# A change to a kernel

A Trainium2 kernel in raw Bass. Each change is traced through the code before it is run; then its result is given, and at the end why.

## The inputs

From the reference program:

~~~python
kernel_name = 'mk_sandwich_d1_jaxref_r8_15763e'
_drawn_inputs = setup_inputs
def setup_inputs(seed: int=0):
    np.random.seed(seed)
    _w = jnp.asarray
    def _L0_attn_setup():
        import jax, jax.numpy as jnp
        import numpy as np
        import math
        B, S, D = (4, 256, 128)
        H = 16
        HD = D // H
        DL = 32
        LAMBDA_DECAY = 0.01
        key = jax.random.key(seed)
        ks = jax.random.split(key, 8)
        sc = lambda fan_in: 1.0 / math.sqrt(fan_in)
        return {'x': jax.random.normal(ks[0], (B, S, D), dtype=jnp.float32), 'W_q': jax.random.normal(ks[1], (D, D), dtype=jnp.float32) * sc(D), 'W_k': jax.random.normal(ks[2], (D, D), dtype=jnp.float32) * sc(D), 'W_v': jax.random.normal(ks[3], (D, D), dtype=jnp.float32) * sc(D), 'W_o': jax.random.normal(ks[4], (D, D), dtype=jnp.float32) * sc(D), 'W_down_kv': jax.random.normal(ks[5], (D, DL), dtype=jnp.float32) * sc(D), 'W_up_k': jax.random.normal(ks[6], (DL, D), dtype=jnp.float32) * sc(DL), 'W_up_v': jax.random.normal(ks[7], (DL, D), dtype=jnp.float32) * sc(DL)}
    _L0_attn_in = _L0_attn_setup()
    def _L0_ffn_setup():
        import jax, jax.numpy as jnp
        import numpy as np
        DIM = 128
        HIDDEN = 384
        SCALE = 1.0 / 127.0
        def _dequant(w_int, dtype):
            return w_int.astype(dtype) * jnp.asarray(SCALE, dtype)
        key = jax.random.key(seed)
        k_x, k_g, k_u, k_d = jax.random.split(key, 4)
        x = jax.random.normal(k_x, (4, 256, DIM), dtype=jnp.float32)
        w_gate = jax.random.randint(k_g, (HIDDEN, DIM), -127, 128, dtype=jnp.int32)
        w_up = jax.random.randint(k_u, (HIDDEN, DIM), -127, 128, dtype=jnp.int32)
        w_down = jax.random.randint(k_d, (DIM, HIDDEN), -127, 128, dtype=jnp.int32)
        return {'x': x, 'w_gate': w_gate, 'w_up': w_up, 'w_down': w_down}
    _L0_ffn_in = _L0_ffn_setup()
    _d = {'L0_attn_x': _L0_attn_in['x'], 'L0_attn_W_q': _L0_attn_in['W_q'], 'L0_attn_W_k': _L0_attn_in['W_k'], 'L0_attn_W_v': _L0_attn_in['W_v'], 'L0_attn_W_o': _L0_attn_in['W_o'], 'L0_attn_W_down_kv': _L0_attn_in['W_down_kv'], 'L0_attn_W_up_k': _L0_attn_in['W_up_k'], 'L0_attn_W_up_v': _L0_attn_in['W_up_v'], 'L0_ffn_w_gate': _L0_ffn_in['w_gate'], 'L0_ffn_w_up': _L0_ffn_in['w_up'], 'L0_ffn_w_down': _L0_ffn_in['w_down']}
    _x0 = _d['L0_attn_x']
    _d['L0_attn_x'] = jax.random.normal(jax.random.fold_in(jax.random.key(seed), 1), (8, 512, 128), dtype=_x0.dtype)
    del _x0
    return _d
def setup_inputs(seed=0):
    import zlib
    import numpy as np
    out = dict(_drawn_inputs(seed))
    spreads = {}
    factors = {}
    for name, (base, spread) in spreads.items():
        noise = np.random.default_rng([zlib.crc32(name.encode()), seed]).standard_normal(out[name].shape)
        drawn = base * np.exp(spread * noise) if base else spread * noise
        out[name] = jnp.asarray(drawn.astype(out[name].dtype))
    for name, factor in factors.items():
        out[name] = (out[name] * factor).astype(out[name].dtype)
    return out
~~~

## The kernel

This version passes the check below. Parts that the changes do not touch are left out, as marked.

~~~python
from contextlib import ExitStack
import concourse.bass as bass
from concourse import mybir
F32 = mybir.dt.float32
BF16 = mybir.dt.bfloat16
I32 = mybir.dt.int32
ALU = mybir.AluOpType
ACT = mybir.ActivationFunctionType
B, S, D = 8, 512, 128
H, HD, DL = 16, 8, 32
HID = 384
P = 128
T = S // P
J = HID // P
HG = 4
NG = H // HG
SLOTS = 2 * T * NG
GS = SLOTS // NG
DECAY = 0.01
SCORE_SCALE = 1.0 / float(D) ** 0.5
DEQUANT = 1.0 / 127.0
EPS = 1e-5
Q_PART = (0, 0, 0, 1, 1, 2)
K_PART = (0, 1, 2, 0, 1, 0)
ROWS = HD * len(Q_PART)
MAX_ROW = 2 * ROWS
ALL_ROWS = MAX_ROW + 3
TWO_ONES = 0x3F803F80
QA, QB, KA, KB = range(4)
PRE = ((0, "xT", 0), (1, "q", 0), (3, "k", 0), (7, "v", 0), (27.5, "maxT", 4))
ATT = ((3.5, "maxT", 1), (11.5, "maxT", 2), (19.5, "maxT", 3), (9, "oT", 0), (18, "oT", 1), (26, "oT", 2))
POST = ((2, "oT", 3), (4, "aT", 0), (5, "y", 0), (13, "x1T", 0), (14, "gate", 0), (15, "gate", 1), (17, "up", 0),
        (19, "gate", 2), (21, "up", 1), (23, "up", 2),
        (24, "down", 0), (25, "down", 1), (27, "down", 2), (29, "down", 3))
LEAD = 12
MAX_TILES = 2
def started(n):
    return max(n, 0) if isinstance(n, int) else n
def runs(p):
    if not isinstance(p, int):
        return True, True, True
    return 0 <= p + 1 < B, 0 <= p < B, p >= 1
def normalises(p):
    return not isinstance(p, int) or p + 2 < B
def jobs(p):
    pre, att, post = runs(p)
    return sorted(((PRE if pre else ()) + (ATT if att else ()) + (POST if post else ())), key=lambda job: job[0])
def jobs_of(p, n):
    return [(kind, i) for slot, kind, i in jobs(p) if slot == n]
def job_number(p, kind, i=0):
    def whole(n):
        return min(n, B) if isinstance(n, int) else n
    before = len(PRE) * whole(p + 1) + len(ATT) * started(p) + len(POST) * started(p - 1)
    return before + [(k, m) for _, k, m in jobs(p)].index((kind, i)) + 1
def max_tiles(p, n):
    g, first = (n + LEAD) // GS, (n + LEAD) % GS * MAX_TILES
    pre, att, _ = runs(p)
# ... lines 58 to 60 left out
def wait(eng, sem, n):
    if isinstance(n, int) and n <= 0:
        return
    eng.wait_ge(sem, n)
def sandwich(nc, x, w_q, w_k, w_v, w_o, w_dkv, w_uk, w_uv, w_gate, w_up, w_down, out):
    with ExitStack() as ctx:
        def sb(name, shape, dt=F32):
            return ctx.enter_context(nc.sbuf_tensor(name, shape, dt))
        def psum(name, shape):
            return ctx.enter_context(nc.psum_tensor(name, shape, F32))
        def sem(name):
            return ctx.enter_context(nc.semaphore(name))
        spill = nc.dram_tensor("qk_parts", (4, 3, P, S), BF16, kind="Internal").ap()
        score = psum("score", [P, 2, 2, S])
        rowscore = psum("rowscore", [P, 2, S])
        o_acc = psum("o_acc", [P, S])
        work = psum("work", [P, S])
        q_op = [sb(f"q_op{i}", [P, H, S], BF16) for i in range(2)]
        ka_op = [sb(f"ka_op{i}", [P, H, S], BF16) for i in range(2)]
        kb_op = [sb(f"kb_op{i}", [P, H, S], BF16) for i in range(2)]
        v_op = [sb(f"v_op{i}", [P, T, H, 32]) for i in range(2)]
        probs = sb("probs", [P, 4, 2, S])
        forms = sb("forms", [P, 4, S])
        parts = sb("parts", [P, 3, 4, S], BF16)
        qk = sb("qk", [P, 2, S])
        x_in = sb("x_in", [P, T, D])
        x_res = sb("x_res", [P, T, D])
        xn = sb("xn", [P, T, D])
# ... lines 89 to 91 left out
        yn = sb("yn", [P, T, D])
        x1 = sb("x1", [P, T, D])
        x1n, x1n_t = x_res, xn_t
# ... lines 95 to 97 left out
        hid = sb("hid", [P, J, S])
# ... lines 99 to 106 left out
        mean_off = [sb(f"mean_off{i}", [P, T]) for i in range(4)]
        ident = sb("ident", [P, P])
        minus_half = sb("minus_half", [P, T])
        grow = sb("grow", [P, 3, S])
        fix_row = sb("fix_row", [P, S + (T - 1) * P])
        fix_key = sb("fix_key", [P, P])
        wq_sb = sb("wq_sb", [P, D])
        wq_raw = attn[:, 0, :]
        wo_sb = sb("wo_sb", [P, D])
        wkv = sb("wkv", [P, 2, D])
        wd_sb = sb("wd_sb", [P, DL])
        wup = sb("wup", [DL, 2, D])
        wkv_sum_t = sb("wkv_sum_t", [P, D])
        lat_t = sb("lat_t", [DL, D])
        wkv_full = sb("wkv_full", [P, 2, D])
        w_int = xn[:, 0:J, :].bitcast(I32), x1n[:, 0:J, :].bitcast(I32), yn[:, 0:J, :].bitcast(I32)
        w_raw = forms[:, 0:3, 0:HID]
        wffn = sb("wffn", [P, 3, J, P])
        x_tiles = x.rearrange("b (t p) d -> b p t d", p=P)
        out_tiles = out.rearrange("b (t p) d -> b p t d", p=P)
        x_loaded, xres_loaded, stored = sem("x_loaded"), sem("xres_loaded"), sem("stored")
        w_loaded, spilled, operands_in, max_in = sem("w_loaded"), sem("spilled"), sem("operands_in"), sem("max_in")
        const_ready, exp_ready, grow_ready = sem("const_ready"), sem("exp_ready"), sem("grow_ready")
        dequantised, sum_ready = sem("dequantised"), sem("sum_ready")
        fold_done, fold_copied = sem("fold_done"), sem("fold_copied")
        turned, turned_copied = sem("turned"), sem("turned_copied")
        op_ones, v_zeroed, v_set = sem("op_ones"), sem("v_zeroed"), sem("v_set")
        job_done, job_read = sem("job_done"), sem("job_read")
        form_ready, part1_ready, rest1_ready = sem("form_ready"), sem("part1_ready"), sem("rest1_ready")
        part2_ready, part3_ready = sem("part2_ready"), sem("part3_ready")
# ... lines 137 to 145 left out
        score_ready, fixed, shifted = sem("score_ready"), sem("fixed"), sem("shifted")
        exp_done, pv_done, o_copied = sem("exp_done"), sem("pv_done"), sem("o_copied")
        den_ready = sem("den_ready")
        passed = {e: sem(f"passed_{e}") for e in ("sp", "dve", "pool")}
        def wait_alone(eng, name, awaited, n):
            if isinstance(n, int):
                wait(eng, awaited, n)
            else:
                eng.wait_ge(awaited, n).then_inc(passed[name], 1)
        DMAS_IN = 4 * 3
        block = ctx.enter_context(nc.Block())
        def over_phases(phase):
            def engine(eng):
                for p in (-2, -1, 0, 1):
                    phase(eng, p, p % 2)
                with eng.Fori(0, (B - 4) // 2) as i:
                    phase(eng, i * 2 + 2, 0)
                    phase(eng, i * 2 + 3, 1)
                for p in (B - 2, B - 1, B):
                    phase(eng, p, p % 2)
            return engine
        def batch_of(dram, b):
            return dram[bass.ds(b, 1)].rearrange("a p t d -> p (a t) d")
        def sync_phase(sp, p, par):
            pre, att, post = runs(p)
            j = p + 1
            nxt = 1 - par
            def maxima_in(gg):
                op, g = (q_op[par] if gg < NG else q_op[nxt]), gg % NG
                wait_alone(sp, "sp", neg3_ready, NG * p + gg + 1)
                for c in range(3):
                    sp.dma_start(op[MAX_ROW + c:MAX_ROW + c + 1, g * HG:(g + 1) * HG, :]
                                 .rearrange("p h (q t) -> p (h q) t", q=T), neg_max[:, c, :]).then_inc(max_in, 16)
            if post:
                wait_alone(sp, "sp", job_done, job_number(p - 1, "x1T") if not isinstance(p, int) or p > 1 else 0)
                sp.dma_start(x_res[:], batch_of(x_tiles, p - 1)).then_inc(xres_loaded, 16)
            if normalises(p):
                wait_alone(sp, "sp", normed[0], 2 * (j + 1))
                sp.dma_start(x_in[:], batch_of(x_tiles, j + 1)).then_inc(x_loaded, 16)
            if pre:
                wait_alone(sp, "sp", operands_in, 16 * DMAS_IN * j)
            if att:
                maxima_in(1)
            if pre:
                for half in range(2):
                    wait_alone(sp, "sp", part3_ready, 2 * j + half + 1)
                    for form in (2 * half, 2 * half + 1):
                        sp.dma_start(spill[form].rearrange("c p t -> p c t"), parts[:, :, form, :]).then_inc(spilled, 16)
            if att:
                maxima_in(2)
            if pre:
                wait_alone(sp, "sp", shifted, SLOTS * (j - 1))
                wait_alone(sp, "sp", op_ones, 2)
                wait_alone(sp, "sp", spilled, 64 * (j + 1))
                for form in range(4):
                    op = (q_op, q_op, ka_op, kb_op)[form][nxt]
                    row = ROWS if form in (QB, KB) else 0
                    for n in (3, 2, 1):
                        if form in (KA, KB):
                            src = spill[form, 0:n].rearrange("c (d h) t -> (c d) (h t)", d=HD)
                        else:
                            src = spill[form, 3 - n:4 - n].rearrange("c (d h) t -> c d (h t)", d=HD) \
                                .broadcast_to([n, HD, H * S])
                        sp.dma_start(op[row:row + n * HD].rearrange("p h t -> p (h t)"), src).then_inc(operands_in, 16)
                        row += n * HD
            if att:
                maxima_in(3)
            if pre:
                maxima_in(4)
        @block.sync
        def _(sp):
            for dst, src in ((wkv[:, 0, :], w_k), (wkv[:, 1, :], w_v), (wd_sb[:], w_dkv), (wup[:, 0, :], w_uk),
                             (wup[:, 1, :], w_uv), (wq_raw, w_q), (wo_sb[:], w_o),
                             (w_int[0], w_gate.rearrange("(j p) d -> p j d", p=P)),
                             (w_int[1], w_up.rearrange("(j p) d -> p j d", p=P)),
                             (w_int[2], w_down.rearrange("d (j p) -> d j p", p=P))):
                sp.dma_start(dst, src).then_inc(w_loaded, 16)
            over_phases(sync_phase)(sp)
            sp.wait_ge(stored, 16 * B)
            sp.wait_ge(spilled, 16 * 4 * B)
        def pe_phase(pe, p, par):
            pre, att, post = runs(p)
# ... lines 228 to 248 left out
            def shift(n):
                g, kt, pair = n // GS, n % GS // 2, n % 2
                pe.wait_ge(fixed, SLOTS * p + n + 1)
                keys = slice(P * kt, P * kt + P)
                for i in range(2):
                    h = g * HG + 2 * pair + i
                    mm = pe.matmul(score[:, n % 2, i, keys], ka_op[par][MAX_ROW:ALL_ROWS, h, keys],
                                   q_op[par][MAX_ROW:ALL_ROWS, h, keys], start=False, stop=True, skip_group_check=True)
                mm.then_inc(shifted, 1)
# ... lines 258 to 276 left out
            def weighted_last():
                if not post:
                    return
                pe.wait_ge(exp_done, SLOTS * p)
                for i in range(HG):
                    mm = pe.matmul(o_acc[32 * i:32 * i + 32, :], v_op[nxt][:, T - 1, H - HG + i, :],
                                   probs[:, (SLOTS - 2 + i // 2) % 4, i % 2, :], start=False, stop=True)
                mm.then_inc(pv_done, 1)
            def turn(src):
                for t in range(T):
                    mm = pe.transpose(work[:, P * t:P * t + P], src(t), ident[:])
                return mm
            def job(kind, i):
                wait(pe, job_read, job_number(p, kind, i) - 1)
                if kind == "xT":
                    pe.wait_ge(normed[0], 2 * (j + 1))
                    mm = turn(lambda t: xn[:, t, :])
                elif kind in "qk":
                    w = wq_sb[:] if kind == "q" else wkv_full[:, 0, :]
                    mm = pe.matmul(work[:], w, xn_t[:], start=True, stop=True)
                elif kind == "v":
                    for t in range(T):
                        mm = pe.matmul(work[:, P * t:P * t + P], xn_t[:, P * t:P * t + P], wkv_full[:, 1, :],
                                       start=True, stop=True)
                elif kind == "maxT":
                    pe.wait_ge(rowscore_used, HG * T * (NG * p + i + 1))
                    mm = pe.transpose(work[0:HG * T, 0:P], row_max[:, i % 2, :], ident[:])
                elif kind == "oT":
                    pe.wait_ge(o_copied, NG * (p - 1 if i == 3 else p) + i + 1)
                    mm = turn(lambda t: o_sb[:, P * t:P * t + P])
                elif kind == "aT":
                    mm = turn(lambda t: attn[:, t, :])
                elif kind == "y":
                    for t in range(T):
                        mm = pe.matmul(work[:, P * t:P * t + P], attn_t[:, P * t:P * t + P], wo_sb[:],
                                       start=True, stop=True)
                elif kind == "x1T":
                    pe.wait_ge(normed[2], 2 * p)
                    mm = turn(lambda t: x1n[:, t, :])
                elif kind in ("gate", "up"):
                    mm = pe.matmul(work[:], wffn[:, 0 if kind == "gate" else 1, i, :], x1n_t[:], start=True, stop=True)
                else:
                    for k in range(J):
                        mm = pe.matmul(work[:, 0:P], hid[:, k, P * i:P * i + P], wffn[:, 2, k, :],
                                       start=k == 0, stop=k == J - 1)
                mm.then_inc(job_done, 1)
            if att:
                scores(0)
            row_scores(0)
            for n in range(SLOTS):
# ... lines 327 to 329 left out
                    shift(n)
                for kind, i in jobs_of(p, n):
                    job(kind, i)
                if n == 0:
                    weighted_last()
                elif att and n % 2 == 0:
                    weighted(n - 2)
# ... lines 337 to 339 left out
                    job(kind, i)
        @block.tensor
        def _(pe):
            pe.wait_ge(const_ready, 1)
            pe.wait_ge(sum_ready, 1)
            pe.transpose(score[:, 0, 0, 0:D], wkv[:, 0, :], ident[:]).then_inc(fold_done, 1)
            pe.wait_ge(fold_copied, 1)
            pe.matmul(score[0:DL, 0, 1, 0:D], wd_sb[:], wkv_sum_t[:], start=True, stop=True).then_inc(fold_done, 1)
            pe.wait_ge(fold_copied, 2)
            for i in range(2):
                mm = pe.matmul(score[:, 0, 0, D * i:D * i + D], lat_t[:], wup[:, i, :], start=True, stop=True)
            mm.then_inc(fold_done, 1)
            for m in range(3):
                pe.wait_ge(dequantised, m + 1)
                for k in range(J):
                    mm = pe.transpose(score[:, 1, m % 2, P * k:P * k + P] if m < 2 else o_acc[:, P * k:P * k + P],
                                      w_raw[:, m, P * k:P * k + P], ident[:])
                mm.then_inc(turned, 1)
            pe.wait_ge(fold_copied, 3)
            pe.wait_ge(turned_copied, 3)
            over_phases(pe_phase)(pe)
        def act_phase(act, p, par):
            pre, att, post = runs(p)
            j, nxt = p + 1, 1 - par
            def norm_apply(src, dst, which, b, half):
                if half == 0:
                    act.wait_ge(scales_ready[which], b + 1)
                for t in (2 * half, 2 * half + 1):
                    ins = nc.scalar.activation(dst[:, t, :], src[:, t, :], ACT.Identity,
                                               scale=rstd[which][:, t:t + 1], bias=mean_off[which][:, t:t + 1])
                ins.then_inc(normed[which], 1)
# ... lines 371 to 375 left out
            def second_part(half):
                f = slice(2 * half, 2 * half + 2)
                act.wait_ge(rest1_ready, 2 * j + half + 1)
                nc.scalar.copy(parts[:, 1, f, :], forms[:, f, :]).then_inc(part2_ready, 1)
            for n in range(SLOTS):
# ... lines 381 to 390 left out
                for kind, i in jobs_of(p, n):
# ... lines 392 to 394 left out
                    if kind == "xT":
                        nc.scalar.copy(xn_t[:], work[:]).then_inc(job_read, 1)
                    elif kind in ("q", "k"):
                        nc.scalar.copy(qk[:, 0 if kind == "q" else 1, :], work[:]).then_inc(job_read, 1)
                    elif kind == "v":
                        wait(act, pv_done, SLOTS // 2 * (j - 1))
                        act.wait_ge(v_set, 2)
                        nc.scalar.copy(v_op[nxt][:, :, :, 0:HD],
                                       work[:].rearrange("p (t h d) -> p t h d", t=T, h=H)).then_inc(job_read, 1)
                    elif kind == "aT":
                        nc.scalar.copy(attn_t, work[:]).then_inc(job_read, 1)
                    elif kind == "y":
                        wait(act, out_ready, p - 1)
# ... lines 408 to 424 left out
                        second_part(0)
                    elif n == 9:
                        second_part(1)
                if normalises(p):
                    if n in (14, 16):
                        norm_apply(x_in, xn, 0, j + 1, (n - 14) // 2)
                if post:
# ... lines 432 to 437 left out
                        norm_apply(yn, yn, 3, p - 1, 1)
        @block.scalar
        def _(act):
            act.wait_ge(exp_ready, 3)
            nc.scalar.activation(grow[:, 0, :], grow[:, 0, :], ACT.Exp, scale=-DECAY)
            nc.scalar.activation(grow[:, 2, :], grow[:, 2, :], ACT.Exp, scale=-DECAY)
            nc.scalar.activation(grow[:, 1, :], grow[:, 1, :], ACT.Exp, scale=DECAY)
            nc.scalar.activation(fix_row[:], fix_row[:], ACT.Exp, scale=2 * DECAY)
            nc.scalar.activation(fix_key[:], fix_key[:], ACT.Exp, scale=2 * DECAY).then_inc(grow_ready, 1)
            act.wait_ge(fold_done, 1)
            nc.scalar.copy(wkv_sum_t[:], score[:, 0, 0, 0:D]).then_inc(fold_copied, 1)
            act.wait_ge(fold_done, 2)
            nc.scalar.copy(lat_t[:], score[0:DL, 0, 1, 0:D]).then_inc(fold_copied, 1)
            act.wait_ge(w_loaded, 16 * 10)
            nc.scalar.copy(wq_sb[:].rearrange("p (d h) -> p h d", h=H), wq_raw.rearrange("p (h d) -> p h d", h=H))
            act.wait_ge(fold_done, 3)
            nc.scalar.copy(wkv_full[:, 0, :].rearrange("p (d h) -> p h d", h=H),
                           score[:, 0, 0, 0:D].rearrange("p (h d) -> p h d", h=H))
            nc.scalar.copy(wkv_full[:, 1, :], score[:, 0, 0, D:2 * D]).then_inc(fold_copied, 1)
            for m in range(3):
                act.wait_ge(turned, m + 1)
                src = score[:, 1, m, 0:HID] if m < 2 else o_acc[:, 0:HID]
                nc.scalar.copy(wffn[:, m], src.rearrange("p (j q) -> p j q", j=J)).then_inc(turned_copied, 1)
            over_phases(act_phase)(act)
        def dve_phase(dve, p, par):
            pre, att, post = runs(p)
            j = p + 1
            def norm_sums(src, which, tiles=range(T)):
                for t in tiles:
                    ins = nc.vector.bn_stats(stats[which][:, t, :], src[:, t, :])
                if t == T - 1:
                    ins.then_inc(ln_step[which], 1)
# ... lines 470 to 478 left out
            def fix(n):
                kt = n % GS // 2
                dve.wait_ge(score_ready, SLOTS * p + n + 1)
                block_ = score[:, n % 2, :, P * kt:P * kt + P]
                nc.vector.tensor_tensor(block_, block_, fix_key[:, None, :].broadcast_to([P, 2, P]),
                                        ALU.mult).then_inc(fixed, 1)
# ... lines 485 to 500 left out
            def split_maxima(n):
                for kind, i in jobs_of(p, n - .5):
                    mg = NG * p + i
                    raw = work[0:HG * T, 0:P]
                    dve.wait_ge(job_done, job_number(p, kind, i))
                    wait(dve, max_in, 48 * mg)
                    nc.vector.tensor_scalar(neg_max[:, 0, :], raw, -1.0, None, ALU.mult).then_inc(neg1_ready, 1)
                    dve.wait_ge(neg1_ready, mg + 1)
                    nc.vector.scalar_tensor_tensor(out=max_rest[:], in0=raw, scalar=-1.0, in1=neg_max[:, 0, :],
                                                   op0=ALU.mult, op1=ALU.subtract).then_inc(job_read, 1)
            for n in range(SLOTS):
                if att:
                    fix(n)
                if jobs_of(p, n):
                    split_maxima(n)
                maximum(n, 0)
                if not jobs_of(p, n):
                    split_maxima(n)
                if post and n == 6:
                    dve.wait_ge(job_read, job_number(p, "y"))
                    norm_sums(yn, 1)
                if normalises(p) and n == 8:
# ... lines 523 to 537 left out
                for kind, i in jobs_of(p, n):
# ... lines 539 to 542 left out
                    elif kind == "up":
                        dve.wait_ge(silu_ready, J * (p - 1) + i + 1)
                        dve.wait_ge(job_done, number)
                        nc.vector.tensor_tensor(hid[:, i, :], th[:, i % 2], work[:], ALU.mult).then_inc(job_read, 1)
        @block.vector
        def _(dve):
            dve.wait_ge(w_loaded, 16 * 10)
            nc.vector.tensor_tensor(wkv[:, 0, :], wkv[:, 0, :], wkv[:, 1, :], ALU.add).then_inc(sum_ready, 1)
            for m in range(3):
                nc.vector.tensor_scalar(w_raw[:, m, :].rearrange("p (j d) -> p j d", j=J), w_int[m], DEQUANT,
                                        0.5 if m == 2 else 1.0, ALU.mult, ALU.mult).then_inc(dequantised, 1)
            dve.wait_ge(const_ready, 3)
            nc.vector.tensor_scalar(fix_row[:], fix_row[:], 0.0, None, ALU.min).then_inc(exp_ready, 1)
            nc.vector.tensor_scalar(fix_key[:], fix_key[:], 0.0, None, ALU.min).then_inc(exp_ready, 1)
            for i in range(2):
                nc.vector.memset(ka_op[i][0:MAX_ROW].rearrange("p h t -> p (h t)").bitcast(F32), 0.0)
                nc.vector.memset(kb_op[i][0:MAX_ROW].rearrange("p h t -> p (h t)").bitcast(F32), 0.0)
                for op in (ka_op, kb_op):
                    ins = nc.vector.memset(op[i][MAX_ROW:ALL_ROWS].rearrange("p h t -> p (h t)").bitcast(I32), TWO_ONES)
                ins.then_inc(op_ones, 1)
            dve.wait_ge(grow_ready, 1)
            over_phases(dve_phase)(dve)
        def pool_phase(pool, p, par):
            pre, att, post = runs(p)
            j = p + 1
            def form(half):
                f = slice(2 * half, 2 * half + 2)
                pool.wait_ge(job_read, job_number(p, "k" if half else "q"))
                wait(pool, part3_ready, 2 * j)
                nc.gpsimd.tensor_tensor(forms[:, f, :], qk[:, half:half + 1, :].broadcast_to([P, 2, S]),
                                        grow[:, half and 1 or 0:(half and 1 or 0) + 2, :],
                                        ALU.mult).then_inc(form_ready, 1)
            def rest(half):
                f = slice(2 * half, 2 * half + 2)
                pool.wait_ge(part1_ready, 2 * j + half + 1)
                nc.gpsimd.tensor_tensor(forms[:, f, :], forms[:, f, :], parts[:, 0, f, :],
                                        ALU.subtract).then_inc(rest1_ready, 1)
            def third_part(half):
                f = slice(2 * half, 2 * half + 2)
                pool.wait_ge(part2_ready, 2 * j + half + 1)
                nc.gpsimd.tensor_tensor(parts[:, 2, f, :], forms[:, f, :], parts[:, 1, f, :],
                                        ALU.subtract).then_inc(part3_ready, 1)
            def inverse_root(which, b):
                pool.wait_ge(ln_step[which], 3 * b + 3)
                nc.gpsimd.tensor_tensor(rstd[which][:], rstd[which][:], minus_half[:], ALU.pow).then_inc(root_ready[which], 1)
                pool.wait_ge(root_ready[which], b + 1)
                nc.gpsimd.tensor_tensor(mean_off[which][:], mean_off[which][:], rstd[which][:],
                                        ALU.mult).then_inc(scales_ready[which], 1)
            for n in range(SLOTS):
# ... lines 592 to 598 left out
                for kind, i in jobs_of(p, n - 1):
                    if kind == "gate":
                        pool.wait_ge(tanh_ready, J * (p - 1) + i + 1)
                        nc.gpsimd.tensor_tensor(th[:, i % 2], th[:, i % 2], gates[:, i % 2], ALU.mult).then_inc(product_ready, 1)
                        pool.wait_ge(product_ready, J * (p - 1) + i + 1)
                        nc.gpsimd.tensor_tensor(th[:, i % 2], th[:, i % 2], gates[:, i % 2], ALU.add).then_inc(silu_ready, 1)
                if pre and n == 2:
                    form(0)
                if pre and n == 4:
                    form(1)
                if pre and n == 5:
                    rest(0)
                if post and n == 6:
                    inverse_root(1, p - 1)
                if pre and n == 7:
                    rest(1)
                if post and n == 8:
                    pool.wait_ge(xres_loaded, 16 * p)
                    pool.wait_ge(normed[1], 2 * p)
                    wait(pool, stored, 16 * (p - 1))
                    nc.gpsimd.tensor_tensor(x1[:], yn[:], x_res[:], ALU.add).then_inc(x1_ready, 1)
                if pre and n == 9:
                    third_part(0)
                if post and n == 9:
                    inverse_root(2, p - 1)
                if pre and n == 10:
                    third_part(1)
                if normalises(p) and n == 11:
                    inverse_root(0, j + 1)
                if post and n == 30:
# ... lines 629 to 635 left out
        def _(pool):
            nc.gpsimd.memset(minus_half[:], -0.5)
            nc.gpsimd.memset(ident[:], 0.0).then_inc(v_zeroed, 1)
            pool.wait_ge(v_zeroed, 1)
            nc.gpsimd.affine_select(out=ident[:], in_=ident[:], compare_op=ALU.not_equal, fill=1.0, base=0,
                                    pattern=[[-1, P]], channel_multiplier=1).then_inc(const_ready, 1)
            nc.gpsimd.iota(fix_row[:], pattern=[[-1, S + (T - 1) * P]], base=(T - 1) * P, channel_multiplier=1,
                           allow_small_or_imprecise_dtypes=True).then_inc(const_ready, 1)
            nc.gpsimd.iota(fix_key[:], pattern=[[1, P]], base=0, channel_multiplier=-1,
                           allow_small_or_imprecise_dtypes=True).then_inc(const_ready, 1)
            nc.gpsimd.iota(grow[:], pattern=[[0, 3], [1, S]], base=-(S // 2), channel_multiplier=0,
                           allow_small_or_imprecise_dtypes=True).then_inc(exp_ready, 1)
            for i in range(2):
                nc.gpsimd.memset(v_op[i][:], 0.0).then_inc(v_zeroed, 1)
                pool.wait_ge(v_zeroed, i + 2)
                nc.gpsimd.memset(v_op[i][:, :, :, HD:HD + 1], 1.0).then_inc(v_set, 1)
            pool.wait_ge(grow_ready, 1)
            pool.wait_ge(turned, 3)
            over_phases(pool_phase)(pool)
INPUTS = ("L0_attn_x", "L0_attn_W_q", "L0_attn_W_k", "L0_attn_W_v", "L0_attn_W_o", "L0_attn_W_down_kv",
          "L0_attn_W_up_k", "L0_attn_W_up_v", "L0_ffn_w_gate", "L0_ffn_w_up", "L0_ffn_w_down")
def kernel(**inputs):
# ... lines 658 to 662 left out
    for name in INPUTS:
        a = np.ascontiguousarray(inputs[name])
        arrays[name] = a
        args.append(nc.dram_tensor(name, a.shape, mybir.dt.from_np(a.dtype), kind="ExternalInput").ap())
    out = nc.dram_tensor("out", (B, S, D), F32, kind="ExternalOutput").ap()
# ... lines 668 to 671 left out
~~~

## The check

Each version is built for the chip and then run in the instruction-level simulator with its race detector on. The run must end, and the outputs must be finite and agree with the reference within bounds. A version can fail by a data race, a semaphore race, a deadlock, NaN or inf, wrong values, a read of memory that it has not written, or a refusal by the build. The simulator fills memory that was never written with NaN and refuses most reads of bytes that still belong to an earlier tile.

## Change 1, to the kernel above

~~~diff
--- before.py
+++ after.py
@@ -32,6 +32,7 @@
 POST = ((2, "oT", 3), (4, "aT", 0), (5, "y", 0), (13, "x1T", 0), (14, "gate", 0), (15, "gate", 1), (17, "up", 0),
         (19, "gate", 2), (21, "up", 1), (23, "up", 2),
         (24, "down", 0), (25, "down", 1), (27, "down", 2), (29, "down", 3))
+SPLIT_STEPS = ((("form", 0), 2), (("form", 1), 4), (("rest", 0), 5), (("rest", 1), 7), (("third", 0), 9), (("third", 1), 10))
 LEAD = 12
 MAX_TILES = 2
 def started(n):
@@ -107,6 +108,7 @@
         mean_off = [sb(f"mean_off{i}", [P, T]) for i in range(4)]
         ident = sb("ident", [P, P])
         minus_half = sb("minus_half", [P, T])
+        ones = sb("ones", [3, S], BF16)
         grow = sb("grow", [P, 3, S])
         fix_row = sb("fix_row", [P, S + (T - 1) * P])
         fix_key = sb("fix_key", [P, P])
@@ -119,18 +121,21 @@
         wkv_sum_t = sb("wkv_sum_t", [P, D])
         lat_t = sb("lat_t", [DL, D])
         wkv_full = sb("wkv_full", [P, 2, D])
-        w_int = xn[:, 0:J, :].bitcast(I32), x1n[:, 0:J, :].bitcast(I32), yn[:, 0:J, :].bitcast(I32)
-        w_raw = forms[:, 0:3, 0:HID]
+        w_int = x1[:, 0:J, :].bitcast(I32), x1n[:, 0:J, :].bitcast(I32), yn[:, 0:J, :].bitcast(I32)
+        w_raw = hid[:, :, 0:HID]
         wffn = sb("wffn", [P, 3, J, P])
         x_tiles = x.rearrange("b (t p) d -> b p t d", p=P)
         out_tiles = out.rearrange("b (t p) d -> b p t d", p=P)
         x_loaded, xres_loaded, stored = sem("x_loaded"), sem("xres_loaded"), sem("stored")
+        kv_loaded = sem("kv_loaded")
         w_loaded, spilled, operands_in, max_in = sem("w_loaded"), sem("spilled"), sem("operands_in"), sem("max_in")
-        const_ready, exp_ready, grow_ready = sem("const_ready"), sem("exp_ready"), sem("grow_ready")
+        ident_ready, ages_ready, distances_ready = sem("ident_ready"), sem("ages_ready"), sem("distances_ready")
+        grow_ready, distances_cut, fix_ready = sem("grow_ready"), sem("distances_cut"), sem("fix_ready")
         dequantised, sum_ready = sem("dequantised"), sem("sum_ready")
         fold_done, fold_copied = sem("fold_done"), sem("fold_copied")
         turned, turned_copied = sem("turned"), sem("turned_copied")
-        op_ones, v_zeroed, v_set = sem("op_ones"), sem("v_zeroed"), sem("v_set")
+        ones_set, op_ones, v_zeroed, v_set = sem("ones_set"), sem("op_ones"), sem("v_zeroed"), sem("v_set")
+        op_zeroed = [sem(f"op_zeroed{i}") for i in range(2)]
         job_done, job_read = sem("job_done"), sem("job_read")
         form_ready, part1_ready, rest1_ready = sem("form_ready"), sem("part1_ready"), sem("rest1_ready")
         part2_ready, part3_ready = sem("part2_ready"), sem("part3_ready")
@@ -156,7 +161,7 @@
         block = ctx.enter_context(nc.Block())
         def over_phases(phase):
             def engine(eng):
-                for p in (-2, -1, 0, 1):
+                for p in (-1, 0, 1):
                     phase(eng, p, p % 2)
                 with eng.Fori(0, (B - 4) // 2) as i:
                     phase(eng, i * 2 + 2, 0)
@@ -166,6 +171,21 @@
             return engine
         def batch_of(dram, b):
             return dram[bass.ds(b, 1)].rearrange("a p t d -> p (a t) d")
+        def zero_rows(ops, op, i):
+            ops.memset(op[i][0:MAX_ROW].rearrange("p h t -> p (h t)").bitcast(F32), 0.0).then_inc(op_zeroed[i], 1)
+        def split(eng, ops, j, step, half):
+            f = slice(2 * half, 2 * half + 2)
+            if step == "form":
+                eng.wait_ge(job_read, job_number(j - 1, "k" if half else "q"))
+                wait(eng, part3_ready, 2 * j)
+                ops.tensor_tensor(forms[:, f, :], qk[:, half:half + 1, :].broadcast_to([P, 2, S]),
+                                  grow[:, half:half + 2, :], ALU.mult).then_inc(form_ready, 1)
+            elif step == "rest":
+                eng.wait_ge(part1_ready, 2 * j + half + 1)
+                ops.tensor_tensor(forms[:, f, :], forms[:, f, :], parts[:, 0, f, :], ALU.subtract).then_inc(rest1_ready, 1)
+            else:
+                eng.wait_ge(part2_ready, 2 * j + half + 1)
+                ops.tensor_tensor(parts[:, 2, f, :], forms[:, f, :], parts[:, 1, f, :], ALU.subtract).then_inc(part3_ready, 1)
         def sync_phase(sp, p, par):
             pre, att, post = runs(p)
             j = p + 1
@@ -184,20 +204,13 @@
                 sp.dma_start(x_in[:], batch_of(x_tiles, j + 1)).then_inc(x_loaded, 16)
             if pre:
                 wait_alone(sp, "sp", operands_in, 16 * DMAS_IN * j)
-            if att:
-                maxima_in(1)
-            if pre:
-                for half in range(2):
-                    wait_alone(sp, "sp", part3_ready, 2 * j + half + 1)
-                    for form in (2 * half, 2 * half + 1):
-                        sp.dma_start(spill[form].rearrange("c p t -> p c t"), parts[:, :, form, :]).then_inc(spilled, 16)
-            if att:
-                maxima_in(2)
-            if pre:
-                wait_alone(sp, "sp", shifted, SLOTS * (j - 1))
-                wait_alone(sp, "sp", op_ones, 2)
-                wait_alone(sp, "sp", spilled, 64 * (j + 1))
-                for form in range(4):
+            def parts_out(half):
+                wait_alone(sp, "sp", part3_ready, 2 * j + half + 1)
+                for form in (2 * half, 2 * half + 1):
+                    sp.dma_start(spill[form].rearrange("c p t -> p c t"), parts[:, :, form, :]).then_inc(spilled, 16)
+            def parts_in(half):
+                wait_alone(sp, "sp", spilled, 64 * j + 32 * (half + 1))
+                for form in (2 * half, 2 * half + 1):
                     op = (q_op, q_op, ka_op, kb_op)[form][nxt]
                     row = ROWS if form in (QB, KB) else 0
                     for n in (3, 2, 1):
@@ -208,18 +221,42 @@
                                 .broadcast_to([n, HD, H * S])
                         sp.dma_start(op[row:row + n * HD].rearrange("p h t -> p (h t)"), src).then_inc(operands_in, 16)
                         row += n * HD
+            if pre and not att:
+                parts_out(0)
+                parts_in(0)
+                parts_out(1)
+                sp.wait_ge(op_zeroed[nxt], 2)
+                parts_in(1)
+            if att:
+                maxima_in(1)
+            if pre and att:
+                parts_out(0)
+                parts_out(1)
+            if att:
+                maxima_in(2)
+            if pre and att:
+                wait_alone(sp, "sp", shifted, SLOTS * (j - 1))
+                if isinstance(p, int) and p == 0:
+                    sp.wait_ge(op_zeroed[nxt], 2)
+                parts_in(0)
+                parts_in(1)
             if att:
                 maxima_in(3)
             if pre:
                 maxima_in(4)
         @block.sync
         def _(sp):
+            sync_phase(sp, -2, 0)
             for dst, src in ((wkv[:, 0, :], w_k), (wkv[:, 1, :], w_v), (wd_sb[:], w_dkv), (wup[:, 0, :], w_uk),
-                             (wup[:, 1, :], w_uv), (wq_raw, w_q), (wo_sb[:], w_o),
-                             (w_int[0], w_gate.rearrange("(j p) d -> p j d", p=P)),
+                             (wup[:, 1, :], w_uv), (wq_raw, w_q)):
+                sp.dma_start(dst, src).then_inc(kv_loaded, 16)
+            for dst, src in ((w_int[0], w_gate.rearrange("(j p) d -> p j d", p=P)),
                              (w_int[1], w_up.rearrange("(j p) d -> p j d", p=P)),
-                             (w_int[2], w_down.rearrange("d (j p) -> d j p", p=P))):
+                             (w_int[2], w_down.rearrange("d (j p) -> d j p", p=P)), (wo_sb[:], w_o)):
                 sp.dma_start(dst, src).then_inc(w_loaded, 16)
+            sp.wait_ge(ones_set, 1)
+            for op in ka_op + kb_op:
+                sp.dma_start(op[MAX_ROW:ALL_ROWS], ones[:, None, :].broadcast_to([3, H, S])).then_inc(op_ones, 16)
             over_phases(sync_phase)(sp)
             sp.wait_ge(stored, 16 * B)
             sp.wait_ge(spilled, 16 * 4 * B)
@@ -282,6 +319,13 @@
                     mm = pe.matmul(o_acc[32 * i:32 * i + 32, :], v_op[nxt][:, T - 1, H - HG + i, :],
                                    probs[:, (SLOTS - 2 + i // 2) % 4, i % 2, :], start=False, stop=True)
                 mm.then_inc(pv_done, 1)
+            def turn_weights():
+                for m in range(3):
+                    pe.wait_ge(dequantised, m + 1)
+                    for k in range(J):
+                        mm = pe.transpose(score[:, 1, m, P * k:P * k + P] if m < 2 else o_acc[:, P * k:P * k + P],
+                                          w_raw[:, m, P * k:P * k + P], ident[:])
+                    mm.then_inc(turned, 1)
             def turn(src):
                 for t in range(T):
                     mm = pe.transpose(work[:, P * t:P * t + P], src(t), ident[:])
@@ -320,6 +364,9 @@
                         mm = pe.matmul(work[:, 0:P], hid[:, k, P * i:P * i + P], wffn[:, 2, k, :],
                                        start=k == 0, stop=k == J - 1)
                 mm.then_inc(job_done, 1)
+            if isinstance(p, int) and p == 0:
+                pe.wait_ge(op_ones, 16 * 4)
+                pe.wait_ge(turned_copied, 3)
             if att:
                 scores(0)
             row_scores(0)
@@ -330,6 +377,8 @@
                     shift(n)
                 for kind, i in jobs_of(p, n):
                     job(kind, i)
+                if pre and not att and n == 8:
+                    turn_weights()
                 if n == 0:
                     weighted_last()
                 elif att and n % 2 == 0:
@@ -340,7 +389,7 @@
                     job(kind, i)
         @block.tensor
         def _(pe):
-            pe.wait_ge(const_ready, 1)
+            pe.wait_ge(ident_ready, 1)
             pe.wait_ge(sum_ready, 1)
             pe.transpose(score[:, 0, 0, 0:D], wkv[:, 0, :], ident[:]).then_inc(fold_done, 1)
             pe.wait_ge(fold_copied, 1)
@@ -349,14 +398,7 @@
             for i in range(2):
                 mm = pe.matmul(score[:, 0, 0, D * i:D * i + D], lat_t[:], wup[:, i, :], start=True, stop=True)
             mm.then_inc(fold_done, 1)
-            for m in range(3):
-                pe.wait_ge(dequantised, m + 1)
-                for k in range(J):
-                    mm = pe.transpose(score[:, 1, m % 2, P * k:P * k + P] if m < 2 else o_acc[:, P * k:P * k + P],
-                                      w_raw[:, m, P * k:P * k + P], ident[:])
-                mm.then_inc(turned, 1)
-            pe.wait_ge(fold_copied, 3)
-            pe.wait_ge(turned_copied, 3)
+            pe.wait_ge(fold_copied, 4)
             over_phases(pe_phase)(pe)
         def act_phase(act, p, par):
             pre, att, post = runs(p)
@@ -398,7 +440,7 @@
                         nc.scalar.copy(qk[:, 0 if kind == "q" else 1, :], work[:]).then_inc(job_read, 1)
                     elif kind == "v":
                         wait(act, pv_done, SLOTS // 2 * (j - 1))
-                        act.wait_ge(v_set, 2)
+                        act.wait_ge(v_set, 1 + nxt)
                         nc.scalar.copy(v_op[nxt][:, :, :, 0:HD],
                                        work[:].rearrange("p (t h d) -> p t h d", t=T, h=H)).then_inc(job_read, 1)
                     elif kind == "aT":
@@ -425,6 +467,14 @@
                         second_part(0)
                     elif n == 9:
                         second_part(1)
+                if pre and not att and n == 10:
+                    act.wait_ge(distances_cut, 2)
+                    nc.scalar.activation(fix_row[:], fix_row[:], ACT.Exp, scale=2 * DECAY)
+                    nc.scalar.activation(fix_key[:], fix_key[:], ACT.Exp, scale=2 * DECAY).then_inc(fix_ready, 1)
+                    for m in range(3):
+                        act.wait_ge(turned, m + 1)
+                        src = score[:, 1, m, 0:HID] if m < 2 else o_acc[:, 0:HID]
+                        nc.scalar.copy(wffn[:, m], src.rearrange("p (j q) -> p j q", j=J)).then_inc(turned_copied, 1)
                 if normalises(p):
                     if n in (14, 16):
                         norm_apply(x_in, xn, 0, j + 1, (n - 14) // 2)
@@ -438,26 +488,22 @@
                         norm_apply(yn, yn, 3, p - 1, 1)
         @block.scalar
         def _(act):
-            act.wait_ge(exp_ready, 3)
+            act.wait_ge(ages_ready, 1)
             nc.scalar.activation(grow[:, 0, :], grow[:, 0, :], ACT.Exp, scale=-DECAY)
             nc.scalar.activation(grow[:, 2, :], grow[:, 2, :], ACT.Exp, scale=-DECAY)
-            nc.scalar.activation(grow[:, 1, :], grow[:, 1, :], ACT.Exp, scale=DECAY)
-            nc.scalar.activation(fix_row[:], fix_row[:], ACT.Exp, scale=2 * DECAY)
-            nc.scalar.activation(fix_key[:], fix_key[:], ACT.Exp, scale=2 * DECAY).then_inc(grow_ready, 1)
+            nc.scalar.activation(grow[:, 1, :], grow[:, 1, :], ACT.Exp, scale=DECAY).then_inc(grow_ready, 1)
             act.wait_ge(fold_done, 1)
             nc.scalar.copy(wkv_sum_t[:], score[:, 0, 0, 0:D]).then_inc(fold_copied, 1)
             act.wait_ge(fold_done, 2)
             nc.scalar.copy(lat_t[:], score[0:DL, 0, 1, 0:D]).then_inc(fold_copied, 1)
-            act.wait_ge(w_loaded, 16 * 10)
-            nc.scalar.copy(wq_sb[:].rearrange("p (d h) -> p h d", h=H), wq_raw.rearrange("p (h d) -> p h d", h=H))
+            act_phase(act, -2, 0)
+            act.wait_ge(kv_loaded, 16 * 6)
+            nc.scalar.copy(wq_sb[:].rearrange("p (d h) -> p h d", h=H),
+                           wq_raw.rearrange("p (h d) -> p h d", h=H)).then_inc(fold_copied, 1)
             act.wait_ge(fold_done, 3)
             nc.scalar.copy(wkv_full[:, 0, :].rearrange("p (d h) -> p h d", h=H),
                            score[:, 0, 0, 0:D].rearrange("p (h d) -> p h d", h=H))
             nc.scalar.copy(wkv_full[:, 1, :], score[:, 0, 0, D:2 * D]).then_inc(fold_copied, 1)
-            for m in range(3):
-                act.wait_ge(turned, m + 1)
-                src = score[:, 1, m, 0:HID] if m < 2 else o_acc[:, 0:HID]
-                nc.scalar.copy(wffn[:, m], src.rearrange("p (j q) -> p j q", j=J)).then_inc(turned_copied, 1)
             over_phases(act_phase)(act)
         def dve_phase(dve, p, par):
             pre, att, post = runs(p)
@@ -513,6 +559,12 @@
                     fix(n)
                 if jobs_of(p, n):
                     split_maxima(n)
+                if pre and not att:
+                    for step, slot in SPLIT_STEPS:
+                        if slot == n:
+                            split(dve, nc.vector, j, *step)
+                    if n == 11:
+                        dve.wait_ge(fix_ready, 1)
                 maximum(n, 0)
                 if not jobs_of(p, n):
                     split_maxima(n)
@@ -546,42 +598,23 @@
                         nc.vector.tensor_tensor(hid[:, i, :], th[:, i % 2], work[:], ALU.mult).then_inc(job_read, 1)
         @block.vector
         def _(dve):
-            dve.wait_ge(w_loaded, 16 * 10)
+            nc.vector.memset(ones[:].bitcast(I32), TWO_ONES).then_inc(ones_set, 1)
+            dve.wait_ge(kv_loaded, 16 * 6)
             nc.vector.tensor_tensor(wkv[:, 0, :], wkv[:, 0, :], wkv[:, 1, :], ALU.add).then_inc(sum_ready, 1)
+            dve_phase(dve, -2, 0)
+            zero_rows(nc.vector, ka_op, 0)
+            dve.wait_ge(w_loaded, 16 * 4)
             for m in range(3):
                 nc.vector.tensor_scalar(w_raw[:, m, :].rearrange("p (j d) -> p j d", j=J), w_int[m], DEQUANT,
                                         0.5 if m == 2 else 1.0, ALU.mult, ALU.mult).then_inc(dequantised, 1)
-            dve.wait_ge(const_ready, 3)
-            nc.vector.tensor_scalar(fix_row[:], fix_row[:], 0.0, None, ALU.min).then_inc(exp_ready, 1)
-            nc.vector.tensor_scalar(fix_key[:], fix_key[:], 0.0, None, ALU.min).then_inc(exp_ready, 1)
-            for i in range(2):
-                nc.vector.memset(ka_op[i][0:MAX_ROW].rearrange("p h t -> p (h t)").bitcast(F32), 0.0)
-                nc.vector.memset(kb_op[i][0:MAX_ROW].rearrange("p h t -> p (h t)").bitcast(F32), 0.0)
-                for op in (ka_op, kb_op):
-                    ins = nc.vector.memset(op[i][MAX_ROW:ALL_ROWS].rearrange("p h t -> p (h t)").bitcast(I32), TWO_ONES)
-                ins.then_inc(op_ones, 1)
+            dve.wait_ge(distances_ready, 2)
+            nc.vector.tensor_scalar(fix_row[:], fix_row[:], 0.0, None, ALU.min).then_inc(distances_cut, 1)
+            nc.vector.tensor_scalar(fix_key[:], fix_key[:], 0.0, None, ALU.min).then_inc(distances_cut, 1)
             dve.wait_ge(grow_ready, 1)
             over_phases(dve_phase)(dve)
         def pool_phase(pool, p, par):
             pre, att, post = runs(p)
             j = p + 1
-            def form(half):
-                f = slice(2 * half, 2 * half + 2)
-                pool.wait_ge(job_read, job_number(p, "k" if half else "q"))
-                wait(pool, part3_ready, 2 * j)
-                nc.gpsimd.tensor_tensor(forms[:, f, :], qk[:, half:half + 1, :].broadcast_to([P, 2, S]),
-                                        grow[:, half and 1 or 0:(half and 1 or 0) + 2, :],
-                                        ALU.mult).then_inc(form_ready, 1)
-            def rest(half):
-                f = slice(2 * half, 2 * half + 2)
-                pool.wait_ge(part1_ready, 2 * j + half + 1)
-                nc.gpsimd.tensor_tensor(forms[:, f, :], forms[:, f, :], parts[:, 0, f, :],
-                                        ALU.subtract).then_inc(rest1_ready, 1)
-            def third_part(half):
-                f = slice(2 * half, 2 * half + 2)
-                pool.wait_ge(part2_ready, 2 * j + half + 1)
-                nc.gpsimd.tensor_tensor(parts[:, 2, f, :], forms[:, f, :], parts[:, 1, f, :],
-                                        ALU.subtract).then_inc(part3_ready, 1)
             def inverse_root(which, b):
                 pool.wait_ge(ln_step[which], 3 * b + 3)
                 nc.gpsimd.tensor_tensor(rstd[which][:], rstd[which][:], minus_half[:], ALU.pow).then_inc(root_ready[which], 1)
@@ -602,27 +635,23 @@
                         nc.gpsimd.tensor_tensor(th[:, i % 2], th[:, i % 2], gates[:, i % 2], ALU.mult).then_inc(product_ready, 1)
                         pool.wait_ge(product_ready, J * (p - 1) + i + 1)
                         nc.gpsimd.tensor_tensor(th[:, i % 2], th[:, i % 2], gates[:, i % 2], ALU.add).then_inc(silu_ready, 1)
-                if pre and n == 2:
-                    form(0)
-                if pre and n == 4:
-                    form(1)
-                if pre and n == 5:
-                    rest(0)
+                if pre and att:
+                    for step, slot in SPLIT_STEPS:
+                        if slot == n and step[0] != "third":
+                            split(pool, nc.gpsimd, j, *step)
                 if post and n == 6:
                     inverse_root(1, p - 1)
-                if pre and n == 7:
-                    rest(1)
                 if post and n == 8:
                     pool.wait_ge(xres_loaded, 16 * p)
                     pool.wait_ge(normed[1], 2 * p)
                     wait(pool, stored, 16 * (p - 1))
                     nc.gpsimd.tensor_tensor(x1[:], yn[:], x_res[:], ALU.add).then_inc(x1_ready, 1)
-                if pre and n == 9:
-                    third_part(0)
+                if pre and att and n == 9:
+                    split(pool, nc.gpsimd, j, "third", 0)
                 if post and n == 9:
                     inverse_root(2, p - 1)
-                if pre and n == 10:
-                    third_part(1)
+                if pre and att and n == 10:
+                    split(pool, nc.gpsimd, j, "third", 1)
                 if normalises(p) and n == 11:
                     inverse_root(0, j + 1)
                 if post and n == 30:
@@ -638,19 +667,22 @@
             nc.gpsimd.memset(ident[:], 0.0).then_inc(v_zeroed, 1)
             pool.wait_ge(v_zeroed, 1)
             nc.gpsimd.affine_select(out=ident[:], in_=ident[:], compare_op=ALU.not_equal, fill=1.0, base=0,
-                                    pattern=[[-1, P]], channel_multiplier=1).then_inc(const_ready, 1)
+                                    pattern=[[-1, P]], channel_multiplier=1).then_inc(ident_ready, 1)
+            nc.gpsimd.iota(grow[:], pattern=[[0, 3], [1, S]], base=-(S // 2), channel_multiplier=0,
+                           allow_small_or_imprecise_dtypes=True).then_inc(ages_ready, 1)
+            pool_phase(pool, -2, 0)
             nc.gpsimd.iota(fix_row[:], pattern=[[-1, S + (T - 1) * P]], base=(T - 1) * P, channel_multiplier=1,
-                           allow_small_or_imprecise_dtypes=True).then_inc(const_ready, 1)
+                           allow_small_or_imprecise_dtypes=True).then_inc(distances_ready, 1)
             nc.gpsimd.iota(fix_key[:], pattern=[[1, P]], base=0, channel_multiplier=-1,
-                           allow_small_or_imprecise_dtypes=True).then_inc(const_ready, 1)
-            nc.gpsimd.iota(grow[:], pattern=[[0, 3], [1, S]], base=-(S // 2), channel_multiplier=0,
-                           allow_small_or_imprecise_dtypes=True).then_inc(exp_ready, 1)
+                           allow_small_or_imprecise_dtypes=True).then_inc(distances_ready, 1)
             for i in range(2):
                 nc.gpsimd.memset(v_op[i][:], 0.0).then_inc(v_zeroed, 1)
                 pool.wait_ge(v_zeroed, i + 2)
                 nc.gpsimd.memset(v_op[i][:, :, :, HD:HD + 1], 1.0).then_inc(v_set, 1)
+                zero_rows(nc.gpsimd, kb_op, i)
+                if i == 1:
+                    zero_rows(nc.gpsimd, ka_op, i)
             pool.wait_ge(grow_ready, 1)
-            pool.wait_ge(turned, 3)
             over_phases(pool_phase)(pool)
 INPUTS = ("L0_attn_x", "L0_attn_W_q", "L0_attn_W_k", "L0_attn_W_v", "L0_attn_W_o", "L0_attn_W_down_kv",
           "L0_attn_W_up_k", "L0_attn_W_up_v", "L0_ffn_w_gate", "L0_ffn_w_up", "L0_ffn_w_down")
~~~

### Trace

1. The diff, hunk by hunk.
 - `SPLIT_STEPS`: a table of slots.
 - `ones` [3, S] bf16: new, 1 KiB per partition.
 - `w_int[0]` moves from `xn` to `x1`; `w_raw` moves from `forms` to `hid`.
 - Semaphores: `kv_loaded`, `ident_ready`, `ages_ready`, `distances_ready`, `distances_cut`, `fix_ready`, `ones_set` and `op_zeroed[2]` are new; `const_ready` and `exp_ready` go.
 - `over_phases` starts at -1; phase -2 is called by hand on SP, ACT, DVE and Pool, but not on PE.
 - `zero_rows` and `split` are new; DVE runs the split in phase -1, Pool later.
 - SP: `parts_out`/`parts_in` by halves, with a new `spilled` threshold; weight DMAs are regrouped; ones rows are written by DMA.
 - PE: `turn_weights` at n=8 of phase -1, waits at p=0, `fold_copied` 4.
 - ACT: `v_set` 1+nxt, fix exponentials and weight copies at n=10.
 - DVE and Pool preambles are reordered.

2. Phase -2. `runs(-2)` is all false and `normalises(-2)` is true. SP's `normed[0]` threshold is 2*(−1+1)=0, so the x load goes out first. PE has no job there, since `jobs(-2)` is empty; the body of `row_scores` is left out. ACT's `act_phase(-2)` needs `scales_ready[0]` ≥ 1, from Pool `inverse_root(0, 0)`, which needs `ln_step` from DVE phase -2. DVE first needs `kv_loaded` 96, which SP issues with nothing to wait for. No cycle shows. `minus_half` is set before the `v_zeroed` wait on Pool, ahead of its use.

3. Fold counts. `kv_loaded` has six DMAs: 96, as both waiters ask. `fold_copied` is raised by `wkv_sum_t`, `lat_t`, `wq_sb` and `wkv_full`: 4, as PE asks. PE reads `wd_sb` and `wup` after `sum_ready`, which DVE raises after `kv_loaded` 96. `w_loaded` has four DMAs: 64, as DVE asks. This closes, `wo_sb` included, because PE passes `dequantised` before any y job.

4. Does a moved weight buffer clash? `xn` is now written by ACT in phase -2, and `w_int[0]` sits in `x1` instead, first written by Pool in phase 1. `x_res` is reloaded in phase 1, after SP has passed `part3_ready` 1 and 2, raised by DVE after its dequantising. `hid` is written by the up jobs in phase 1 or later, after `job_done` counts that PE raises behind `turn_weights`. `forms` is no longer shared, so the removed Pool wait on `turned` loses nothing there.

5. `turn_weights`. `score[:, 1, 0]`, `score[:, 1, 1]` and `o_acc` are three separate banks (S fp32 = 2 KiB each). ACT reads them after `turned` 1, 2, 3, and PE at p=0 waits `turned_copied` 3 before `scores(0)`. ACT's earlier reads of `score[:, 0, 0]` end with `fold_copied` 4. Does n=10 on ACT deadlock? PE reaches n=8 after xT, q, k and v, which need job reads up to k and, for xT, `normed[0]` 2 from ACT's phase -2; `dequantised` was raised before DVE's phase -1. It closes.

6. `fix_row`/`fix_key`. Pool iota raises `distances_ready` to 2, DVE cuts, ACT exponentiates after `distances_cut` 2, and DVE waits `fix_ready` 1 at n=11. Max tiles for the next batch begin where n+12 reaches 32, so n=20, if the left-out `maximum` follows `max_tiles`. `fix` itself needs att, phase 0.

7. The split on DVE in phase -1, j=0. `form` at 2 and 4 waits `job_read` 2 and 3; `rest` waits `part1_ready` 1, 2; `third` waits `part2_ready` 1, 2. ACT's `second_part(1)` at n=9 needs `rest1_ready` 2, raised at DVE slot 7. `first_part` is left out. In phase 0 Pool's `form` waits `part3_ready` 2, so DVE's last reads of `forms` are done. Slices `grow[:, half:half+2, :]` equal the old ones. It closes.

8. Zeroed and ones rows. `op_zeroed[0]` gets one from DVE (`ka_op`) and one from Pool (`kb_op`); `op_zeroed[1]` gets two from Pool. SP waits for the full 2 before writing K rows. `parts_in(0)` in phase -1 touches only `q_op[0]` rows 0 to 95, never zeroed, so running it earlier is harmless. `op_ones` is four DMAs, 64, awaited in full by PE at p=0 before `scores(0)`. The ones rows are 96 to 98. `v_set` 1+nxt gives 1 for `v_op[0]` and 2 for `v_op[1]`, in the Pool's order.

9. The `spilled` threshold: `wait_alone(sp, "sp", spilled, 64 * j + 32 * (half + 1))`.
 - Phase -1, j=0: `parts_out(0)` issues two DMAs, 32 in all. `parts_in(0)` waits 32. Then `parts_out(1)`, and the wait for 64. Each wait equals everything issued: sound.
 - Phase 0, j=1: `parts_out(0)` and `parts_out(1)` both go out, four DMAs, total 64+64=128. After `maxima_in(2)` and the `shifted` wait, `parts_in(0)` waits for 64+32=96.

10. Can 96 be met by the wrong increments? All four DMAs are issued by then, and each adds up to 16. Half 1's two DMAs can supply 32, or a mixture can, while a DMA of half 0 still lacks engine completions. The Trainium skill's DMA page states that completion is not FIFO per issuing engine and that two DMAs in flight sharing one semaphore let the later one's increments fill the earlier one's count. `parts_in(0)` then reads `spill[0]` and `spill[1]`, DRAM bytes that half 0 writes.

11. Does some line between close it? `maxima_in(2)` waits `neg3_ready` and issues `max_in` DMAs; neither waits on `spilled`. `shifted` at SLOTS*(j-1)=0 is skipped, and `op_zeroed[1]` is memsets. ACT may wait on `spilled` in the left-out `first_part`, but for this batch's own stores that could only come in the next batch. The old code waited 64*(j+1)=128, the full count, before any read. The same partial wait recurs in the middle trips, p=2 with j=3: 224 of 256, and in the last, p=6 with j=7: 480 of 512. `parts_in(1)` waits the full 128, but after the q reads are issued.

12. Weighing. Start-up folds, zeroing and weight turns close by their counts. What remains is phase 0's wait for `spilled` 96 with 128 issued: a wait that different increments can meet, with the DRAM read of `spill` as its consequence. Values would probably be right in a run where the stores have long landed, so the race detector is the expected reporter, and the semaphore race is met at the wait, before the data race behind it. The forecast is a semaphore race; the doubt is whether stores from one queue are treated as ordered.

Verdict before the run: it fails with a semaphore race (chance of passing: 24 in 100).

### Result

The version failed with a semaphore race.

~~~text
SemaphoreRace: SP (I-114) waits for semaphore $105 spilled >= 96, which can be met by SP (I-103) (incremented it to 80), SP (I-104) (incremented it to 96) and also by SP (I-106) (incremented it to 112), SP (I-107) (incremented it to 128): on hardware the wait may pass after either.
~~~

## Trying a fix

Steps 9 to 11 found it: I-114 is `parts_in(0)`'s wait for 96 in phase 0, after I-103, I-104, I-106 and I-107 are all issued. With `att` the wait must be 64*(j+1); phase -1, which issues by halves, keeps 32 and 64.

~~~diff
--- before.py
+++ after.py
@@ -210,5 +210,5 @@
                     sp.dma_start(spill[form].rearrange("c p t -> p c t"), parts[:, :, form, :]).then_inc(spilled, 16)
             def parts_in(half):
-                wait_alone(sp, "sp", spilled, 64 * j + 32 * (half + 1))
+                wait_alone(sp, "sp", spilled, 64 * (j + 1) if att else 32 * (half + 1))
                 for form in (2 * half, 2 * half + 1):
                     op = (q_op, q_op, ka_op, kb_op)[form][nxt]
~~~

In phases 0 to B - 2 both waits ask for every increment issued so far, as before the change, so no subset of stores can meet them. Phase -1 waits for 32 before the second half is issued, then for 64. The second wait is a repeat and cannot block. No count or space changes. The doubt lies in faults after the first report, in the reordered start-up or in left-out lines. Chance of passing: 83 in 100.

The patched version passed the check.

The repeated wait that cannot block is the second one of phases 0 to B - 2. In phase -1 the wait for 64 is no repeat: it follows the stores of half 1 and can block until they land.

The run confirms that the full count clears the report and that no further fault showed in the simulator; the patched version was not run on a chip. The patch cures the fault. From phase 0 on it gives up starting the loads of half 0 while stores of half 1 are in flight; phase -1 keeps its split. A semaphore per half would be another place to mend.

## Why change 1 failed

The rule is in the Trainium skill's DMA page: completion is not FIFO per issuing engine, and two DMAs in flight on one semaphore let the later fill the earlier's count. Before the change, one wait for `64 * (j + 1)` stood ahead of every read of `spill`.

By that page a chip could be harmed too: the loads into `q_op` could read stale `spill` bytes, those of the batch before, since phase -1 already wrote all four forms (not run).

The trace in hindsight. The verdict was right, by the real cause. Step 9 decided it by setting the threshold beside what had been issued; step 10 gave the completion rule and step 11 found no line between that waits on `spilled`. Recounted, the figures of step 11 for p=2 and p=6 both hold. Steps 2, 6, 7 and 11 touch left-out lines of `row_scores`, `maximum` and `first_part`, and say so. The result settles the closing doubt for this wait: the checker does not treat the increments of these stores from one queue as ordered. The patched version keeps all the start-up changes that steps 2 to 8 closed, and the simulator found no fault there.

To carry over. When a wait on a shared DMA semaphore is split into partial counts, compare each threshold with everything already issued on that semaphore at that point, in every branch; a threshold below the issued total does not identify which transfers have landed, unless the increments it leaves out are ordered after those it counts.
